# Decoder block: self-attention, eight cross-attention turns and a routed feed-forward

A Trainium2 kernel in raw Bass, and a series of changes to it. Each change is traced through the code, then its result is given.

The kernel runs two halves of 1024 tokens, eight 128-token tiles each, through self-attention, eight cross-attention turns and a feed-forward stage with top-two routing, adding each stage's result to `x` in SBUF. SP loads tokens, context and weight pieces and stores the result. ScalarE and Pool or VectorE split operands into high and low float32r parts, and TensorE multiplies them in three products into the PSUM banks `acc` and `y`. VectorE, ScalarE and Pool share normalisation, softmax and routing. All order across engines comes from counting semaphores: `Count` records a starting value and the increments per stage, and `Place.at` turns "k completions in this stage, turn and half" into a threshold.

## The inputs

The reference program's inputs, by name, type and shape:

~~~text
x: float32 [32, 64, 512]
ctx_4096: float32 [32, 64, 512]
mask_1x1xSxS2_ff0: float32 [1, 1, 64, 64]
L0_attn_wq: float32 [512, 512]
L0_attn_wk: float32 [512, 128]
L0_attn_wv: float32 [512, 128]
L0_attn_wo: float32 [512, 512]
L0_xattn_Wq: float32 [4096, 512]
L0_xattn_Wk: float32 [1024, 512]
L0_xattn_Wv: float32 [1024, 512]
L0_xattn_Wo: float32 [512, 4096]
L0_xattn_q_norm_w: float32 [128]
L0_xattn_k_norm_w: float32 [128]
L0_ffn_gate_w: float32 [512, 8]
L0_ffn_up_w: float32 [512, 1024]
L0_ffn_down_w: float32 [1024, 512]
L0_ffn_fc1_w: float32 [512, 256]
L0_ffn_fc2_w: float32 [256, 512]
L0_ffn_expert_w: float32 [256, 256]
L0_ffn_ln_gamma: float32 [512]
L0_ffn_ln_beta: float32 [512]
~~~

## The kernel

This version passes the check below. Parts that the changes do not touch are left out, as marked.

~~~python
from contextlib import ExitStack
import numpy as np
import concourse.bass as bass
from concourse import mybir
F32 = mybir.dt.float32
FR = mybir.dt.float32r
ALU = mybir.AluOpType
ACT = mybir.ActivationFunctionType
AX_X = mybir.AxisListType.X
P = 128
D = 512
KC = D // P
SEQ = 64
BATCH = 32
HALVES = 2
HALF = BATCH * SEQ // HALVES
NT = HALF // P
NSEQ = HALF // SEQ
NG = 8
REP = 4
HD1 = 16
HD2 = 128
INNER = 1024
LAT = 256
NE = 8
EPS = 1e-5
COLS = 512
UNITS1 = NSEQ * 2
CHUNKS = NT // 2
# ... lines 30 to 32 left out
LEAD = 2
PRING = 4
W_KV, W_Q, W_O, W_OT = 0, 1024, 3072, 5120
W_H = 4096
class Count:
    def __init__(self, sem, n0, n1, n2, n3, by=1):
        self.sem, self.n0, self.n1, self.n2, self.n3, self.by = sem, n0, n1, n2, n3, by
class Place:
    def __init__(self, stage, half, turn=None):
        self.stage, self.half, self.turn = stage, half, turn
    def at(self, c, k):
        value = c.n0 + k
        if self.stage > 1:
            value += c.n1
        if self.stage > 2:
            value += NG * c.n2
        value = self.half * (c.by * (c.n1 + NG * c.n2 + c.n3)) + c.by * value
        if self.stage == 2 and c.n2:
            value = value + self.turn * (c.by * c.n2)
        return value
def decoder_block(nc, x_in, ctx_in, mask_in, w_self, w_cross, qn_in, kn_in, w_ffn,
                  f1g_in, expt_in, fc2_in, gamma_in, beta_in, out):
    with ExitStack() as stack:
        def sb(name, shape, dt=F32):
            return stack.enter_context(nc.sbuf_tensor(name, shape, dt))
        def bank(name):
            return stack.enter_context(nc.psum_tensor(name, [P, COLS], F32))
        credited = []
        def count(name, n0, n1, n2, n3, by=1):
            c = Count(stack.enter_context(nc.semaphore(name)), n0, n1, n2, n3, by)
            if n0:
                credited.append(c)
            return c
        x = sb("x", [P, NT, D])
        xn_hi, xn_lo = sb("xn_hi", [P, KC, HALF], FR), sb("xn_lo", [P, KC, HALF], FR)
        cx_hi, cx_lo = sb("cx_hi", [P, KC, HALF], FR), sb("cx_lo", [P, KC, HALF], FR)
        dn_hi = cx_hi[:].rearrange("p k t -> p (k t)")
        dn_lo = cx_lo[:].rearrange("p k t -> p (k t)")
        w_hi, w_lo = sb("w_hi", [P, 6144], FR), sb("w_lo", [P, 6144], FR)
# ... lines 72 to 83 left out
        xn = sb("xn", [P, 2, D])
        w23_hi, w23_lo = sb("w23_hi", [P, 2, D], FR), sb("w23_lo", [P, 2, D], FR)
        f1g_hi, f1g_lo = sb("f1g_hi", [P, KC, LAT + NE], FR), sb("f1g_lo", [P, KC, LAT + NE], FR)
        gamma, beta = sb("gamma", [P, D]), sb("beta", [P, D])
        latt_hi, latt_lo = sb("latt_hi", [P, 2, 2 * P], FR), sb("latt_lo", [P, 2, 2 * P], FR)
        scrap = sb("scrap", [P, 2])
        squares = sb("squares", [P, 2, REP, P], mybir.dt.bfloat16)
        ident = sb("ident", [P, P])
        causal, mask = sb("causal", [P, SEQ]), sb("mask", [P, SEQ])
        gsel = sb("gsel", [P, NG])
        qkn = sb("qkn", [P, 4])
        mhalf = sb("mhalf", [P, 16])
        bn = sb("bn", [P, NT, 6])
# ... lines 97 to 121 left out
        y = [bank("y0"), bank("y1")]
        const_step = count("const_step", 0, 0, 0, 0)
        const_ld, const_made, wqk_made, w23_rdy, w23_hi_done, w23_lo_done, f1g_hi_done, f1g_lo_done = (
            count(n, 0, 0, 0, 0) for n in ("const_ld", "const_made", "wqk_made", "w23_rdy", "w23_hi_done",
                                           "w23_lo_done", "f1g_hi_done", "f1g_lo_done"))
        x_ld = [count(f"x_ld{i}", 0, 1, 0, 0, by=16) for i in range(4)]
        x_st = [count(f"x_st{i}", 1, 0, 0, 1, by=16) for i in range(NT)]
        ctx_ld = [count(f"ctx_ld{i}", 0, NT // 2, 0, 0, by=16) for i in range(2)]
        w_ld = [count(f"w_ld{i}", 0, 3, 3, 4, by=16) for i in range(2)]
        w_hi_done = count("w_hi_done", 0, 6, 6, 8)
        w_lo_done = count("w_lo_done", 2, 6, 6, 8)
        zone_clear = count("zone_clear", 0, 2, 0, 0)
        acc_rdy = count("acc_rdy", 1, ACC1, ACC2, ACC3)
        acc_free = [count(f"acc_free{i}", 1, ACC1 // 2, ACC2 // 2, ACC3 // 2) for i in range(2)]
        ctx_hi_done = count("ctx_hi_done", 0, NT, 0, 0)
        ln_bn, ln_aggr, ln_veps, ln_rstd, ln_xn, ln_hi_done = (
            count(n, 0, 2 * NT, 0, NT) for n in ("ln_bn", "ln_aggr", "ln_veps", "ln_rstd", "ln_xn", "ln_hi_done"))
        kv_act = count("kv_act", 0, 0, 4, 0)
        k_ve, k_rs, k_nrm = (count(n, 0, 0, 1, 0) for n in ("k_ve", "k_rs", "k_nrm"))
        q_ve, q_rs, q_nrm = (count(n, 0, 0, CHUNKS, 0) for n in ("q_ve", "q_rs", "q_nrm"))
        kbd_done = count("kbd_done", 0, NSEQ, 0, 0)
        vbd_done = count("vbd_done", 0, NSEQ, 0, 0)
        pv_done = count("pv_done", 0, UNITS1, 0, 0)
        ot_rdy = count("ot_rdy", 0, 0, NT, 0)
        sc_rdy, s_add, s_max, s_sub, s_exp, s_sum, s_rec, s_nrm, pt_rdy, pt_done = (
            count(n, 1, UNITS1, CHUNKS, 0) for n in ("sc_rdy", "s_add", "s_max", "s_sub", "s_exp", "s_sum",
                                                     "s_rec", "s_nrm", "pt_rdy", "pt_done"))
        ot_hi_done = count("ot_hi_done", 0, NT, NT, 0)
        ot_lo_done = count("ot_lo_done", 2, NT, NT, 0)
        y_rdy = count("y_rdy", 1, NT, NT, NT)
        y_free = count("y_free", 2, NT, NT, NT)
        hsq_done, ht_hi_done, ht_lo_done = (
            count(n, 0, 0, 0, 4 * CHUNKS) for n in ("hsq_done", "ht_hi_done", "ht_lo_done"))
        latt_hi_done = count("latt_hi_done", 0, 0, 0, CHUNKS)
        top_done, route_done, y_bn, y_aggr, y_ve, y_rs, xb_done, x_out = (
            count(n, 0, 0, 0, NT) for n in ("top_done", "route_done", "y_bn", "y_aggr", "y_ve", "y_rs",
                                            "xb_done", "x_out"))
        block = stack.enter_context(nc.Block())
        A1_CTX, A1_LN1, A1_KV, A1_Q, A1_KT, A1_LN2 = 0, NT, 2 * NT, 2 * NT + 4, 3 * NT + 4, 3 * NT + 6
# ... lines 161 to 164 left out
        PIECES = [(W_KV, 512), (W_KV + 512, 512), (W_Q, 1024), (W_Q + 1024, 1024), (W_O, 1024), (W_O + 1024, 1024)]
        def piece_target(stage_no, n, part):
            if stage_no < 3:
                at, width = PIECES[n]
                return (w_hi, w_lo)[part][:, at:at + width], width
            if n < 4:
                return (dn_hi, dn_lo)[part][:, n * 1024:(n + 1) * 1024], 1024
            return (w_hi, w_lo)[part][:, (n - 4) * 1024:(n - 3) * 1024], 1024
        def evacuated(eng, at, n):
            eng.wait_ge(acc_free[n % 2].sem, at(acc_free[n % 2], n // 2 + 1))
        def tile_of(a, i):
            return a[:, :, i * P:(i + 1) * P]
        def carry_wait_dve():
            nc.vector.memset(scrap[:, 0:1], 0.0)
        def carry_wait_pool():
            nc.gpsimd.tensor_tensor(scrap[:, 1:2], mhalf[:, 0:1], mhalf[:, 0:1], ALU.mult)
        def blocks(columns):
            return columns[:].rearrange("p (k t) -> p k t", k=4)
        def by_sequence(columns):
            return columns.rearrange("p (b h q) -> p b h q", b=2, h=REP)
        def by_head(columns):
            return columns.rearrange("p (h b q) -> p b h q", b=2, h=REP)
        def spread(small, count_, width):
            return small.unsqueeze(2).to_broadcast([P, count_, width])
        def own_block(r, g2):
            base = vbd[g2 * SEQ:(g2 + 1) * SEQ, r, 0, g2 * HD1:(g2 + 1) * HD1]
            return bass.AP(tensor=base.tensor, offset=base.offset, ap=[base.ap[0], [P + 2 * HD1, 4], [1, HD1]])
        @block.sync
        def _(sp):
            for c in credited:
                sp.sem_inc(c.sem, c.n0 * c.by)
            sp.dma_start(qkn[:, 0:1], qn_in).then_inc(const_ld.sem, 16)
            sp.dma_start(qkn[:, 1:2], kn_in).then_inc(const_ld.sem, 16)
            sp.dma_start(mask[0:SEQ, :], mask_in).then_inc(const_ld.sem, 16)
            sp.dma_start(mask[SEQ:P, :], mask_in).then_inc(const_ld.sem, 16)
            sp.dma_start(f1g_raw, f1g_in).then_inc(const_ld.sem, 16)
            sp.dma_start(expt_raw, expt_in).then_inc(const_ld.sem, 16)
            sp.dma_start(fc2_raw, fc2_in).then_inc(const_ld.sem, 16)
            sp.dma_start(gamma[:], gamma_in.to_broadcast([P, D])).then_inc(const_ld.sem, 16)
            sp.dma_start(beta[:], beta_in.to_broadcast([P, D])).then_inc(const_ld.sem, 16)
            def load_piece(at, source, n):
                sp.wait_ge(w_lo_done.sem, at(w_lo_done, n - 1))
                width = source.shape[-1]
                sp.dma_start(stage[:, n % 2, 0:width], source).then_inc(w_ld[n % 2].sem, 16)
            def load_attention_pieces(at, source, which):
                for n in which:
                    column, width = PIECES[n]
                    load_piece(at, source[:, column:column + width], n)
            with sp.Fori(0, HALVES) as half:
                at = Place(1, half).at
                x_half = x_in[bass.ds(half, 1)].rearrange("o t p d -> (o p) t d")
                c_half = ctx_in[bass.ds(half, 1)].rearrange("o t p d -> (o p) t d")
                def load_ctx(i):
                    if i < 2:
                        sp.wait_ge(acc_rdy.sem, at(acc_rdy, 0))
                    else:
                        sp.wait_ge(acc_rdy.sem, at(acc_rdy, A1_CTX + i - 1))
                    sp.dma_start(ctile[:, i % 2, :], c_half[:, i, :]).then_inc(ctx_ld[i % 2].sem, 16)
                def load_x(i):
                    for t in (2 * i, 2 * i + 1):
                        sp.wait_ge(x_st[t].sem, at(x_st[t], 0))
                    sp.dma_start(x[:, 2 * i:2 * i + 2, :], x_half[:, 2 * i:2 * i + 2, :]).then_inc(x_ld[i].sem, 16)
                load_ctx(0)
                load_ctx(1)
                load_x(0)
                load_x(1)
                load_ctx(2)
                load_ctx(3)
                load_x(2)
                load_x(3)
                load_attention_pieces(at, w_self, range(2))
                for i in range(4, NT):
                    load_ctx(i)
                load_attention_pieces(at, w_self, range(2, 6))
                with sp.Fori(0, NG) as turn:
                    load_attention_pieces(Place(2, half, turn).at,
                                          w_cross[bass.ds(turn, 1)].rearrange("o p n -> (o p) n"), range(6))
                at = Place(3, half).at
                for n in range(8):
                    load_piece(at, w_ffn[n], n)
                out_half = out[bass.ds(half, 1)].rearrange("o t p d -> (o p) t d")
                for t in range(NT):
                    sp.wait_ge(x_out.sem, at(x_out, t + 1))
                    sp.dma_start(out_half[:, t, :], x[:, t, :]).then_inc(x_st[t].sem, 16)
            for t in range(NT):
                sp.wait_ge(x_st[t].sem, 16 * (HALVES + 1))
        @block.tensor
        def _(pe):
            def split_mm(target, l_hi, l_lo, r_hi, r_lo, first, last):
                nc.tensor.matmul(target, l_hi, r_hi, start=first, stop=False)
                nc.tensor.matmul(target, l_hi, r_lo, start=False, stop=False)
                return nc.tensor.matmul(target, l_lo, r_hi, start=False, stop=last)
            def acc_bank(at, n):
                pe.wait_ge(acc_free[n % 2].sem, at(acc_free[n % 2], n // 2))
                return acc[n % 2]
            def pieces_split(at, n):
                pe.wait_ge(w_hi_done.sem, at(w_hi_done, n))
                pe.wait_ge(w_lo_done.sem, at(w_lo_done, n))
            def transpose_tile(at, n, source):
                to = acc_bank(at, n)
                for k in range(4):
                    ins = nc.tensor.transpose(to[:, k * P:(k + 1) * P], source[:, k * P:(k + 1) * P], ident[:])
                ins.then_inc(acc_rdy.sem, 1)
            def layernorm_tiles(at, base, first):
                for i in range(NT):
                    pe.wait_ge(ln_xn.sem, at(ln_xn, first + i + 1))
                    transpose_tile(at, base + i, xn[:, i % 2, :])
            def project_kv(at, base, a_hi, a_lo):
                pieces_split(at, 2)
                for m in range(NT // 2):
                    to = acc_bank(at, base + m)
                    for t in range(2):
                        i = 2 * m + t
                        for k in range(KC):
                            w = slice(W_KV + k * 256, W_KV + (k + 1) * 256)
                            ins = split_mm(to[:, t * 256:(t + 1) * 256],
                                           a_hi[:, k, i * P:(i + 1) * P], a_lo[:, k, i * P:(i + 1) * P],
                                           w_hi[:, w], w_lo[:, w], k == 0, k == KC - 1)
                    ins.then_inc(acc_rdy.sem, 1)
            def transpose_keys(at, base):
                keys = kraw[:].rearrange("p t d -> p (t d)")
                for m in range(2):
                    transpose_tile(at, base + m, keys[:, m * COLS:(m + 1) * COLS])
            def transpose_probs(at, u):
                pe.wait_ge(s_nrm.sem, at(s_nrm, u + 1))
                pe.wait_ge(pt_done.sem, at(pt_done, u))
                for k in range(4):
                    ins = nc.tensor.transpose(pt[:, k * P:(k + 1) * P], prob[:, u % PRING, k * P:(k + 1) * P], ident[:])
                ins.then_inc(pt_rdy.sem, 1)
            def project_out(at, i):
                pe.wait_ge(ot_hi_done.sem, at(ot_hi_done, i + 1))
                pe.wait_ge(ot_lo_done.sem, at(ot_lo_done, i + 1))
                pe.wait_ge(y_free.sem, at(y_free, i - 1))
                if i == 0:
                    pieces_split(at, 6)
                hi, lo = (blocks(o[:, i % 2, :]) for o in (ot_hi, ot_lo))
                for h in range(REP):
                    w = slice(W_O + h * D, W_O + (h + 1) * D)
                    ins = split_mm(y[i % 2][:], hi[:, h], lo[:, h], w_hi[:, w], w_lo[:, w], h == 0, h == REP - 1)
                ins.then_inc(y_rdy.sem, 1)
# ... lines 305 to 313 left out
            with pe.Fori(0, HALVES) as half:
# ... lines 315 to 323 left out
                for s in range(2):
                    for r in range(REP):
                        n = s * REP + r
                        to = acc_bank(at, A1_Q + n)
                        for k in range(KC):
                            w = slice(W_Q + k * D + r * P, W_Q + k * D + (r + 1) * P)
                            ins = split_mm(to[:], w_hi[:, w], w_lo[:, w],
                                           xn_hi[:, k, s * COLS:(s + 1) * COLS], xn_lo[:, k, s * COLS:(s + 1) * COLS],
                                           k == 0, k == KC - 1)
                        ins.then_inc(acc_rdy.sem, 1)
                transpose_keys(at, A1_KT)
                def scores1(u):
                    b, rp = u // 2, u % 2
                    if u == 0:
                        evacuated(pe, at, A1_Q + 6)
                        evacuated(pe, at, A1_Q + 7)
                    pe.wait_ge(kbd_done.sem, at(kbd_done, b + 1))
                    pe.wait_ge(s_add.sem, at(s_add, u))
                    nc.tensor.matmul(sc[:], q1t[:, b, 2 * rp:2 * rp + 2, :].rearrange("p r q -> p (r q)"),
                                     kbd[:, b % 2].rearrange("p g k -> p (g k)"), start=True, stop=True
                                     ).then_inc(sc_rdy.sem, 1)
                def values1(u):
                    b, rp = u // 2, u % 2
                    i = b // 2
                    pe.wait_ge(pt_done.sem, at(pt_done, u + 1))
                    pe.wait_ge(vbd_done.sem, at(vbd_done, b + 1))
                    if u % 4 == 0:
                        pe.wait_ge(ot_lo_done.sem, at(ot_lo_done, i - 1))
                    column = (b % 2) * 256 + rp * P
                    for k in range(4):
                        ins = nc.tensor.matmul(ot[i % 2][:, column:column + P], vbd[:, b % 2, k, :],
                                               probt[:, u % 2, k * P:(k + 1) * P], start=k == 0, stop=k == 3)
                    ins.then_inc(pv_done.sem, 1)
# ... lines 357 to 368 left out
                with pe.Fori(0, NG) as turn:
                    at = Place(2, half, turn).at
                    def queries(i):
                        to = acc_bank(at, A2_QP[i])
                        for k in range(KC):
                            w = slice(W_Q + k * D, W_Q + (k + 1) * D)
                            ins = split_mm(to[:], xn_hi[:, k, i * P:(i + 1) * P], xn_lo[:, k, i * P:(i + 1) * P],
                                           w_hi[:, w], w_lo[:, w], k == 0, k == KC - 1)
                        ins.then_inc(acc_rdy.sem, 1)
                    def transpose_queries(c):
                        pe.wait_ge(q_nrm.sem, at(q_nrm, c + 1))
                        for i in (2 * c, 2 * c + 1):
                            transpose_tile(at, A2_QT[i], qraw[:, i % 4].rearrange("p h d -> p (h d)"))
                    def scores2(c):
                        evacuated(pe, at, A2_QT[2 * c])
                        evacuated(pe, at, A2_QT[2 * c + 1])
                        pe.wait_ge(s_add.sem, at(s_add, c))
                        for t in range(2):
                            for j in range(2):
                                for b in range(2):
                                    column = ((t * 2 + j) * 2 + b) * SEQ
                                    token = t * P + b * SEQ
                                    ins = nc.tensor.matmul(
                                        sc[:, column:column + SEQ],
                                        q2t[:, c % 2, t, b, 2 * j:2 * j + 2, :].rearrange("p h q -> p (h q)"),
                                        kt[:, 2 * c * P + token:2 * c * P + token + SEQ], start=True, stop=True)
                        ins.then_inc(sc_rdy.sem, 1)
                    def values2(c):
                        pe.wait_ge(pt_done.sem, at(pt_done, c + 1))
                        for t in range(2):
                            i = 2 * c + t
                            pe.wait_ge(ot_lo_done.sem, at(ot_lo_done, i - 1))
                            for b in range(2):
                                ins = nc.tensor.matmul(ot[t][:, b * 256:(b + 1) * 256], vpad[:, i, b, :],
                                                       probt[:, c % 2, t * 256:(t + 1) * 256], start=True, stop=True)
                            ins.then_inc(ot_rdy.sem, 1)
                    for b in range(2):
                        pe.wait_ge(acc_free[b].sem, at(acc_free[b], 0))
                    project_kv(at, A2_KV, cx_hi, cx_lo)
                    pieces_split(at, 4)
# ... lines 409 to 473 left out
        def _(act):
# ... lines 475 to 494 left out
            def transposed_hi(at, n, target, done):
                act.wait_ge(acc_rdy.sem, at(acc_rdy, n + 1))
                nc.scalar.copy(target, blocks(acc[n % 2])).then_inc(done.sem, 1)
            def exps(at, u):
                act.wait_ge(s_sub.sem, at(s_sub, u + 1))
                nc.scalar.activation(prob[:, u % PRING, :], prob[:, u % PRING, :], ACT.Exp).then_inc(s_exp.sem, 1)
            def evacuate_probs(at, u):
                act.wait_ge(pt_rdy.sem, at(pt_rdy, u + 1))
                nc.scalar.copy(probt[:, u % 2, :], pt[:]).then_inc(pt_done.sem, 1)
            def output_hi(i):
                nc.scalar.copy(by_head(ot_hi[:, i % 2, :]), by_sequence(ot[i % 2][:])).then_inc(ot_hi_done.sem, 1)
# ... lines 506 to 512 left out
            with act.Fori(0, HALVES) as half:
# ... lines 514 to 541 left out
                def spread_values(b):
                    if b == 0:
                        act.wait_ge(zone_clear.sem, at(zone_clear, 1))
                        evacuated(act, at, A1_KV + 2)
                        evacuated(act, at, A1_KV + 3)
                    if b >= 2:
                        act.wait_ge(pv_done.sem, at(pv_done, 2 * b - 2))
                    rows = slice((b % 2) * SEQ, (b % 2 + 1) * SEQ)
                    values = vraw[rows, b // 2, :].rearrange("p (i g d) -> p g i d", i=4, g=2)
                    for g2 in range(2):
                        ins = nc.scalar.copy(own_block(b % 2, g2), values[:, g2])
                    ins.then_inc(vbd_done.sem, 1)
# ... lines 554 to 569 left out
                with act.Fori(0, NG) as turn:
                    at = Place(2, half, turn).at
                    def evacuate_queries(i):
                        n = A2_QP[i]
                        act.wait_ge(acc_rdy.sem, at(acc_rdy, n + 1))
                        nc.scalar.copy(qraw[:, i % 4], blocks(acc[n % 2]))
                        for h in range(REP):
                            ins = nc.scalar.activation(squares[:, n % 2, h, :], acc[n % 2][:, h * P:(h + 1) * P],
                                                       ACT.Square,
                                                       accum_out=qss[:, (i // 2) % 2, i % 2, h:h + 1])
                        ins.then_inc(acc_free[n % 2].sem, 1)
                    def evacuate_transposed_queries(c):
                        for t in range(2):
                            n = A2_QT[2 * c + t]
                            act.wait_ge(acc_rdy.sem, at(acc_rdy, n + 1))
                            nc.scalar.copy(q2t[:, c % 2, t],
                                           acc[n % 2][:].rearrange("p (h b q) -> p b h q", h=REP, b=2)
                                           ).then_inc(acc_free[n % 2].sem, 1)
                    def outputs_hi(c):
                        for i in (2 * c, 2 * c + 1):
                            act.wait_ge(ot_rdy.sem, at(ot_rdy, i + 1))
                            output_hi(i)
                    for n in range(4):
                        split_piece(at, 2, n)
                    for m in range(NT // 2):
                        n = A2_KV + m
                        act.wait_ge(acc_rdy.sem, at(acc_rdy, n + 1))
                        kv = acc[n % 2][:].rearrange("p (t c) -> p t c", t=2)
                        nc.scalar.copy(kraw[:, 2 * m:2 * m + 2, :], kv[:, :, 0:P])
                        for t in range(2):
                            ins = nc.scalar.activation(squares[:, n % 2, t, :], kv[:, t, 0:P], ACT.Square,
                                                       accum_out=kss[:, 2 * m + t:2 * m + t + 1])
                        ins.then_inc(kv_act.sem, 1)
                    for i in range(4):
                        evacuate_queries(i)
                    for m in range(2):
                        n = A2_KT + m
                        act.wait_ge(acc_rdy.sem, at(acc_rdy, n + 1))
                        nc.scalar.mul(kt[:, m * COLS:(m + 1) * COLS], acc[n % 2][:], qkn[:, 2:3]
                                      ).then_inc(acc_free[n % 2].sem, 1)
                    evacuate_transposed_queries(0)
                    split_piece(at, 2, 4)
# ... lines 612 to 636 left out
                for n in range(4, 8):
                    split_piece(at, 3, n)
                for q in range(CHUNKS):
                    def rectify(m):
                        n = A3_UP + 7 * q + m
                        act.wait_ge(acc_rdy.sem, at(acc_rdy, n + 1))
                        nc.scalar.activation(relu[:, m % 2, :], acc[n % 2][:], ACT.Relu
                                             ).then_inc(acc_free[n % 2].sem, 1)
                    def hidden_hi(m):
                        act.wait_ge(hsq_done.sem, at(hsq_done, 4 * q + m + 1))
                        nc.scalar.copy(ht_hi[:, 2 * m:2 * m + 2, :].rearrange("p f t -> p (f t)"), hsq[:, m % 2, :]
                                       ).then_inc(ht_hi_done.sem, 1)
                    rectify(0)
                    rectify(1)
# ... lines 651 to 656 left out
                    n = A3_LATT + 7 * q
                    act.wait_ge(acc_rdy.sem, at(acc_rdy, n + 1))
                    nc.scalar.copy(latt_hi[:].rearrange("p l t -> p (l t)"), acc[n % 2][:]).then_inc(latt_hi_done.sem, 1)
        @block.vector
        def _(dve):
            def rest(target, whole, high):
                return nc.vector.tensor_tensor(target, whole, high.bitcast(F32), ALU.subtract)
            def transposed_lo(at, n, hi, lo, done, k):
                dve.wait_ge(done.sem, at(done, k))
                rest(lo, blocks(acc[n % 2]), hi).then_inc(acc_free[n % 2].sem, 1)
            def statistics(at, first, i):
                nc.vector.bn_stats(bn[:, i, :], x[:, i, :]).then_inc(ln_bn.sem, 1)
                dve.wait_ge(ln_bn.sem, at(ln_bn, first + i + 1))
                carry_wait_dve()
                nc.vector.bn_aggr(mv[:, i, :], bn[:, i, :]).then_inc(ln_aggr.sem, 1)
                dve.wait_ge(ln_aggr.sem, at(ln_aggr, first + i + 1))
                nc.vector.tensor_scalar(veps[:, i:i + 1], mv[:, i, 1:2], EPS, None, ALU.add).then_inc(ln_veps.sem, 1)
            def normalise(at, first, base, i):
                dve.wait_ge(ln_rstd.sem, at(ln_rstd, first + i + 1))
                if i >= 2:
                    dve.wait_ge(acc_rdy.sem, at(acc_rdy, base + i - 1))
                nc.vector.tensor_scalar(xn[:, i % 2, :], x[:, i, :], mv[:, i, 0:1], rstd[:, i:i + 1],
                                        ALU.subtract, ALU.mult).then_inc(ln_xn.sem, 1)
            def layernorm(at, first, base, before=lambda i: None):
                for i in range(NT + 1):
                    if i < NT:
                        normalise(at, first, base, i)
                    if i >= 1:
                        transposed_lo(at, base + i - 1, tile_of(xn_hi, i - 1), tile_of(xn_lo, i - 1),
                                      ln_hi_done, first + i)
                    before(i + 2)
            def add_and_max(at, u, added):
                dve.wait_ge(sc_rdy.sem, at(sc_rdy, u + 1))
                grouped = prob[:, u % PRING, :].rearrange("p (g k) -> p g k", g=8)
                nc.vector.tensor_tensor(grouped, sc[:].rearrange("p (g k) -> p g k", g=8),
                                        added[:].unsqueeze(1).to_broadcast([P, 8, SEQ]), ALU.add).then_inc(s_add.sem, 1)
                dve.wait_ge(s_add.sem, at(s_add, u + 1))
                nc.vector.tensor_reduce(pmax[:, u % PRING, :], grouped, AX_X, ALU.max).then_inc(s_max.sem, 1)
            def sums(at, u):
                dve.wait_ge(s_exp.sem, at(s_exp, u + 1))
                nc.vector.tensor_reduce(psum_[:, u % PRING, :],
                                        prob[:, u % PRING, :].rearrange("p (g k) -> p g k", g=8),
                                        AX_X, ALU.add).then_inc(s_sum.sem, 1)
                dve.wait_ge(s_sum.sem, at(s_sum, u + 1))
                nc.vector.reciprocal(prec[:, u % PRING, :], psum_[:, u % PRING, :]).then_inc(s_rec.sem, 1)
            def output_lo(at, i):
                dve.wait_ge(ot_hi_done.sem, at(ot_hi_done, i + 1))
                rest(by_head(ot_lo[:, i % 2, :]), by_sequence(ot[i % 2][:]), by_head(ot_hi[:, i % 2, :])).then_inc(ot_lo_done.sem, 1)
            def update_x(at, i):
                dve.wait_ge(y_rdy.sem, at(y_rdy, i + 1))
                nc.vector.tensor_tensor(x[:, i, :], y[i % 2][:], x[:, i, :], ALU.add).then_inc(y_free.sem, 1)
            dve.wait_ge(const_ld.sem, 16 * 9)
            dve.wait_ge(const_made.sem, 1)
            nc.vector.tensor_scalar(qkn[:, 2:3], qkn[:, 0:1], qkn[:, 1:2], HD2 ** -0.5, ALU.mult, ALU.mult
                                    ).then_inc(wqk_made.sem, 1)
            for l in range(2):
                dve.wait_ge(w23_hi_done.sem, l + 1)
                rest(w23_lo[:, l, :], y[l][:], w23_hi[:, l, :]).then_inc(w23_lo_done.sem, 1)
            with dve.Fori(0, HALVES) as half:
# ... lines 716 to 721 left out
                def spread_keys(b):
                    if b == 0:
                        evacuated(dve, at, A1_KT)
                        evacuated(dve, at, A1_KT + 1)
                    if b >= 2:
                        dve.wait_ge(sc_rdy.sem, at(sc_rdy, 2 * b - 2))
                    nc.vector.tensor_tensor(kbd[:, b % 2], kt[:, b * SEQ:(b + 1) * SEQ].unsqueeze(1).to_broadcast(
                        [P, NG, SEQ]), spread(gsel[:], NG, SEQ), ALU.mult).then_inc(kbd_done.sem, 1)
# ... lines 730 to 748 left out
                    def query_variance(c):
                        evacuated(dve, at, A2_QP[2 * c])
                        evacuated(dve, at, A2_QP[2 * c + 1])
                        nc.vector.tensor_scalar(qve[:, c % 2, :], qss[:, c % 2].rearrange("p t h -> p (t h)"),
                                                1.0 / HD2, EPS, ALU.mult, ALU.add).then_inc(q_ve.sem, 1)
                    def scale_queries(c):
                        dve.wait_ge(q_rs.sem, at(q_rs, c + 1))
                        t = 2 * (c % 2)
                        q = qraw[:, t:t + 2].rearrange("p t h d -> p (t h) d")
                        nc.vector.tensor_tensor(q, q, spread(qrs[:, c % 2, :], 2 * REP, HD2), ALU.mult
                                                ).then_inc(q_nrm.sem, 1)
                    def outputs_lo(c):
                        output_lo(at, 2 * c)
                        output_lo(at, 2 * c + 1)
                    def updates_x(c):
                        update_x(at, 2 * c)
                        update_x(at, 2 * c + 1)
# ... lines 766 to 803 left out
                at = Place(3, half).at
                dve.wait_ge(y_free.sem, at(y_free, 0))
                statistics(at, 0, 0)
                statistics(at, 0, 1)
                layernorm(at, 0, A3_LN, lambda i: statistics(at, 0, i) if i < NT else None)
                for q in range(CHUNKS):
                    def square(m):
                        evacuated(dve, at, A3_UP + 7 * q + m)
                        if 4 * q + m >= 2:
                            dve.wait_ge(ht_lo_done.sem, at(ht_lo_done, 4 * q + m - 1))
                        nc.vector.tensor_tensor(hsq[:, m % 2, :], relu[:, m % 2, :], relu[:, m % 2, :], ALU.mult
                                                ).then_inc(hsq_done.sem, 1)
                    def hidden_lo(m):
                        dve.wait_ge(ht_hi_done.sem, at(ht_hi_done, 4 * q + m + 1))
                        rest(ht_lo[:, 2 * m:2 * m + 2, :].rearrange("p f t -> p (f t)"), hsq[:, m % 2, :],
                             ht_hi[:, 2 * m:2 * m + 2, :].rearrange("p f t -> p (f t)")).then_inc(ht_lo_done.sem, 1)
                    square(0)
                    square(1)
# ... lines 822 to 827 left out
                    for t in range(2):
                        n = A3_LAT + 7 * q + t
                        i = 2 * q + t
                        dve.wait_ge(acc_rdy.sem, at(acc_rdy, n + 1))
                        carry_wait_dve()
                        nc.vector.max(top8[:, t, :], acc[n % 2][:, LAT:LAT + NE]).then_inc(top_done.sem, 1)
                        dve.wait_ge(top_done.sem, at(top_done, i + 1))
                        nc.vector.tensor_tensor(route[:, t:t + 1], top8[:, t, 0:1], top8[:, t, 1:2], ALU.add
                                                ).then_inc(route_done.sem, 1)
                        dve.wait_ge(route_done.sem, at(route_done, i + 1))
                        nc.vector.tensor_scalar(latn[:, t, :], acc[n % 2][:, 0:LAT], route[:, t:t + 1], None, ALU.mult
                                                ).then_inc(acc_free[n % 2].sem, 1)
                    n = A3_LATT + 7 * q
                    dve.wait_ge(latt_hi_done.sem, at(latt_hi_done, q + 1))
                    rest(latt_lo[:].rearrange("p l t -> p (l t)"), acc[n % 2][:],
                         latt_hi[:].rearrange("p l t -> p (l t)")).then_inc(acc_free[n % 2].sem, 1)
                    for t in range(2):
                        i = 2 * q + t
                        dve.wait_ge(y_rdy.sem, at(y_rdy, i + 1))
                        nc.vector.bn_stats(ybn[:, t, :], y[t][:]).then_inc(y_bn.sem, 1)
                        dve.wait_ge(y_bn.sem, at(y_bn, i + 1))
                        carry_wait_dve()
                        nc.vector.bn_aggr(ymv[:, t, :], ybn[:, t, :]).then_inc(y_aggr.sem, 1)
                        dve.wait_ge(y_aggr.sem, at(y_aggr, i + 1))
                        nc.vector.tensor_scalar(yve[:, t:t + 1], ymv[:, t, 1:2], EPS, None, ALU.add
                                                ).then_inc(y_ve.sem, 1)
                        if i >= 2:
                            dve.wait_ge(x_out.sem, at(x_out, i - 1))
                        nc.vector.scalar_tensor_tensor(znorm[:, t, :], y[t][:], ymv[:, t, 0:1], gamma[:],
                                                       ALU.subtract, ALU.mult).then_inc(y_free.sem, 1)
                        dve.wait_ge(y_free.sem, at(y_free, i + 1))
                        dve.wait_ge(y_rs.sem, at(y_rs, i + 1))
                        dve.wait_ge(xb_done.sem, at(xb_done, i + 1))
                        nc.vector.scalar_tensor_tensor(x[:, i, :], znorm[:, t, :], yrs[:, t:t + 1], x[:, i, :],
                                                       ALU.mult, ALU.add).then_inc(x_out.sem, 1)
        @block.gpsimd
        def _(pool):
            def split_piece(at, stage_no, n):
                pool.wait_ge(w_hi_done.sem, at(w_hi_done, n + 1))
                high, width = piece_target(stage_no, n, 0)
                low, _ = piece_target(stage_no, n, 1)
                nc.gpsimd.tensor_tensor(low, stage[:, n % 2, 0:width], high.bitcast(F32), ALU.subtract
                                        ).then_inc(w_lo_done.sem, 1)
            def rsqrt(target, source, width):
                return nc.gpsimd.tensor_tensor(target, source, mhalf[:, 0:width], ALU.pow)
            def layernorm_rstd(at, first, i):
                pool.wait_ge(ln_veps.sem, at(ln_veps, first + i + 1))
                rsqrt(rstd[:, i:i + 1], veps[:, i:i + 1], 1).then_inc(ln_rstd.sem, 1)
            def subtract_max(at, u):
                pool.wait_ge(s_max.sem, at(s_max, u + 1))
                pr = prob[:, u % PRING, :].rearrange("p (g k) -> p g k", g=8)
                nc.gpsimd.tensor_tensor(pr, pr, spread(pmax[:, u % PRING, :], 8, SEQ), ALU.subtract
                                        ).then_inc(s_sub.sem, 1)
            def normalise_probs(at, u):
                pool.wait_ge(s_rec.sem, at(s_rec, u + 1))
                pr = prob[:, u % PRING, :].rearrange("p (g k) -> p g k", g=8)
                nc.gpsimd.tensor_tensor(pr, pr, spread(prec[:, u % PRING, :], 8, SEQ), ALU.mult).then_inc(s_nrm.sem, 1)
            steps = [0]
            def made(ins):
                steps[0] += 1
                ins.then_inc(const_step.sem, 1)
                pool.wait_ge(const_step.sem, steps[0])
            made(nc.gpsimd.memset(ident[:], 0.0))
            made(nc.gpsimd.affine_select(out=ident[:], in_=ident[:], compare_op=ALU.not_equal, fill=1.0, base=0,
# ... lines 892 to 899 left out
                                         pattern=[[-HD1, NG]], channel_multiplier=1))
            made(nc.gpsimd.affine_select(out=gsel[:], in_=gsel[:], compare_op=ALU.is_ge, fill=0.0, base=HD1 - 1,
                                         pattern=[[HD1, NG]], channel_multiplier=-1))
            made(nc.gpsimd.memset(scrap[:, 1:2], 0.0))
            nc.gpsimd.memset(mhalf[:], -0.5).then_inc(const_made.sem, 1)
            pool.wait_ge(const_made.sem, 1)
            pool.wait_ge(const_ld.sem, 16 * 9)
            pool.wait_ge(f1g_hi_done.sem, 1)
            nc.gpsimd.tensor_tensor(f1g_lo[:], f1g_raw, f1g_hi[:].bitcast(F32), ALU.subtract).then_inc(f1g_lo_done.sem, 1)
            with pool.Fori(0, HALVES) as half:
                at = Place(1, half).at
                pool.wait_ge(y_rdy.sem, at(y_rdy, 0))
                carry_wait_pool()
                nc.gpsimd.memset(zone[:, 0:1024], 0.0).then_inc(zone_clear.sem, 1)
                for i in range(NT):
                    layernorm_rstd(at, 0, i)
# ... lines 916 to 922 left out
                for i in range(NT):
                    layernorm_rstd(at, NT, i)
                pool.wait_ge(pv_done.sem, at(pv_done, UNITS1))
                carry_wait_pool()
                nc.gpsimd.memset(zone[:], 0.0).then_inc(zone_clear.sem, 1)
                with pool.Fori(0, NG) as turn:
                    at = Place(2, half, turn).at
                    def query_rsqrt(c):
                        pool.wait_ge(q_ve.sem, at(q_ve, c + 1))
                        rsqrt(qrs[:, c % 2, :], qve[:, c % 2, :], 2 * REP).then_inc(q_rs.sem, 1)
                    for n in range(4):
                        split_piece(at, 2, n)
# ... lines 935 to 963 left out
def kernel(**inputs):
# ... lines 965 to 967 left out
    def by_partition(w):
        return w.reshape(-1, P, w.shape[-1]).transpose(1, 0, 2)
    def flat(w):
        return w.reshape(P, -1)
# ... lines 972 to 1006 left out
    args = [nc.dram_tensor(k, v.shape, mybir.dt.from_np(v.dtype), kind="ExternalInput").ap() for k, v in arrays.items()]
    out = nc.dram_tensor("out_x", (HALVES, NT, P, D), F32, kind="ExternalOutput").ap()
# ... lines 1009 to 1012 left out
~~~

## The check

Each version is built for the chip and then run in the instruction-level simulator with its race detector on. The run must end, and the outputs must be finite and agree with the reference within bounds. A version can fail by a data race (a PSUM bank conflict among them), a semaphore race, a deadlock, NaN or inf, wrong values, a read of memory that it has not written, or a refusal by the build. The simulator fills memory that was never written with NaN and refuses most reads of bytes that still belong to an earlier tile.

## Change 1, to the kernel above

~~~diff
--- before.py
+++ after.py
@@ -222,7 +222,7 @@
                     sp.dma_start(ctile[:, i % 2, :], c_half[:, i, :]).then_inc(ctx_ld[i % 2].sem, 16)
                 def load_x(i):
                     for t in (2 * i, 2 * i + 1):
-                        sp.wait_ge(x_st[t].sem, at(x_st[t], 0))
+                        sp.wait_ge(x_st[t].sem, half * 16)
                     sp.dma_start(x[:, 2 * i:2 * i + 2, :], x_half[:, 2 * i:2 * i + 2, :]).then_inc(x_ld[i].sem, 16)
                 load_ctx(0)
                 load_ctx(1)
@@ -247,7 +247,7 @@
                     sp.wait_ge(x_out.sem, at(x_out, t + 1))
                     sp.dma_start(out_half[:, t, :], x[:, t, :]).then_inc(x_st[t].sem, 16)
             for t in range(NT):
-                sp.wait_ge(x_st[t].sem, 16 * (HALVES + 1))
+                sp.wait_ge(x_st[t].sem, 16 * HALVES)
         @block.tensor
         def _(pe):
             def split_mm(target, l_hi, l_lo, r_hi, r_lo, first, last):
~~~

The change makes `load_x` wait for `half * 16` on `x_st[t]` instead of `at(x_st[t], 0)`, and lowers the final wait on each `x_st[t]` to `16 * HALVES`. Two things are to be checked: whether `load_x` in the second half overwrites `x` only after the first half's store of that tile has landed, and whether the final `x_st` wait covers the last half's stores.

`x_st` is declared with `n0` = 1, `n3` = 1 and `by=16`, and SP first credits each `x_st[t]` with 16. In the second half `half * 16` is 16, which the credit alone meets, so the wait in `load_x` asks for no store. The store and the load of a tile are both 128-partition copies on SP's queue. The Trainium skill's page "DMA: Bandwidth & Descriptors" states that within one queue of one engine an earlier descriptor has finished reading when a later one completes. That order, not the wait, is all that protects the store's read of `x`; its landing is no longer demanded.

The final wait asks for `16 * HALVES` = 32. Each `x_st[t]` receives 16 from the credit, 16 from the first half's store and 16 from the second half's, 48 in all. The value 32 is reached by the credit and the first store.

No later line waits on `x_st`, since `load_x` precedes the stores in the loop body. For all `NT` = 8 tiles the program can end with the second half's store still in flight, and no engine is ordered behind it.

Verdict: it fails with a semaphore race.

Result: the version failed with a semaphore race.

~~~text
SemaphoreRace: The program ends on core 0 but no engine of the core is ordered after these semaphore increments. Wait for each on core 0 before the program ends (a plain Pool drain also waits for Pool's own DMAs):
  semaphore $113 x_st0: SP (I-301) (incremented it to 48)
  semaphore $114 x_st1: SP (I-305) (incremented it to 48)
  semaphore $115 x_st2: SP (I-309) (incremented it to 48)
  semaphore $116 x_st3: SP (I-313) (incremented it to 48)
  semaphore $117 x_st4: SP (I-317) (incremented it to 48)
  semaphore $118 x_st5: SP (I-321) (incremented it to 48)
  semaphore $119 x_st6: SP (I-325) (incremented it to 48)
  semaphore $120 x_st7: SP (I-329) (incremented it to 48)
~~~

## Change 2, to the kernel above

~~~diff
--- before.py
+++ after.py
@@ -851,8 +851,6 @@
                         dve.wait_ge(y_aggr.sem, at(y_aggr, i + 1))
                         nc.vector.tensor_scalar(yve[:, t:t + 1], ymv[:, t, 1:2], EPS, None, ALU.add
                                                 ).then_inc(y_ve.sem, 1)
-                        if i >= 2:
-                            dve.wait_ge(x_out.sem, at(x_out, i - 1))
                         nc.vector.scalar_tensor_tensor(znorm[:, t, :], y[t][:], ymv[:, t, 0:1], gamma[:],
                                                        ALU.subtract, ALU.mult).then_inc(y_free.sem, 1)
                         dve.wait_ge(y_free.sem, at(y_free, i + 1))
@@ -903,6 +901,8 @@
             made(nc.gpsimd.memset(scrap[:, 1:2], 0.0))
             nc.gpsimd.memset(mhalf[:], -0.5).then_inc(const_made.sem, 1)
             pool.wait_ge(const_made.sem, 1)
+            nc.gpsimd.memset(scrap[:, 1:2], 0.0).then_inc(w_lo_done.sem, 1)
+            pool.wait_ge(w_lo_done.sem, 1)
             pool.wait_ge(const_ld.sem, 16 * 9)
             pool.wait_ge(f1g_hi_done.sem, 1)
             nc.gpsimd.tensor_tensor(f1g_lo[:], f1g_raw, f1g_hi[:].bitcast(F32), ALU.subtract).then_inc(f1g_lo_done.sem, 1)
~~~

The change drops the `x_out` wait before the `znorm` write and adds a startup Pool memset of `scrap` that increments `w_lo_done` and is waited for. Two things are to be checked: whether `znorm[:, t, :]` is rewritten only after the earlier `x_out` instruction has read it, and whether every `w_lo_done` wait in `load_piece` and `pieces_split` still stands for the split it names.

The last reader of `znorm[:, t, :]` before tile `i` is the `x_out` instruction of tile `i - 2`, also on VectorE. Between it and the rewrite stand `nc.vector.bn_stats(ybn[:, t, :], y[t][:])` and a wait for `y_bn` at `i + 1`, which only that later instruction reaches. VectorE's queue is strict FIFO, so the reader lies behind this wait and the rewrite stays ordered.

`w_lo_done` keeps `n0` = 2 and SP still credits 2. The memset adds a third increment that `Place.at` does not count. `load_piece` for piece 2 asks for 2 + 1 = 3, met with no split done; `pieces_split(at, 2)` asks for 4, met after one split. Both are one short.

The new `pool.wait_ge(w_lo_done.sem, 1)` breaks sooner. SP's credit of 2 and Pool's memset of 1 have no order between them, and either one satisfies 1, so the wait does not stand for the memset. Pool meets it in its startup, whereas SP loads piece 2 only inside its loop, after the context loads up to tile 7.

Verdict: it fails with a semaphore race.

Result: the version failed with a semaphore race.

~~~text
SemaphoreRace: Pool (I-5619) waits for semaphore $126 w_lo_done >= 1, which can be met by SP (I-60) (incremented it to 2) and also by Pool (I-5616) (incremented it to 3): on hardware the wait may pass after either.
~~~

## Change 3, to the kernel above

~~~diff
--- before.py
+++ after.py
@@ -57,12 +57,8 @@
             return stack.enter_context(nc.sbuf_tensor(name, shape, dt))
         def bank(name):
             return stack.enter_context(nc.psum_tensor(name, [P, COLS], F32))
-        credited = []
         def count(name, n0, n1, n2, n3, by=1):
-            c = Count(stack.enter_context(nc.semaphore(name)), n0, n1, n2, n3, by)
-            if n0:
-                credited.append(c)
-            return c
+            return Count(stack.enter_context(nc.semaphore(name)), n0, n1, n2, n3, by)
         x = sb("x", [P, NT, D])
         xn_hi, xn_lo = sb("xn_hi", [P, KC, HALF], FR), sb("xn_lo", [P, KC, HALF], FR)
         cx_hi, cx_lo = sb("cx_hi", [P, KC, HALF], FR), sb("cx_lo", [P, KC, HALF], FR)
@@ -125,14 +121,14 @@
             count(n, 0, 0, 0, 0) for n in ("const_ld", "const_made", "wqk_made", "w23_rdy", "w23_hi_done",
                                            "w23_lo_done", "f1g_hi_done", "f1g_lo_done"))
         x_ld = [count(f"x_ld{i}", 0, 1, 0, 0, by=16) for i in range(4)]
-        x_st = [count(f"x_st{i}", 1, 0, 0, 1, by=16) for i in range(NT)]
+        x_st = [count(f"x_st{i}", 0, 0, 0, 1, by=16) for i in range(NT)]
         ctx_ld = [count(f"ctx_ld{i}", 0, NT // 2, 0, 0, by=16) for i in range(2)]
         w_ld = [count(f"w_ld{i}", 0, 3, 3, 4, by=16) for i in range(2)]
         w_hi_done = count("w_hi_done", 0, 6, 6, 8)
-        w_lo_done = count("w_lo_done", 2, 6, 6, 8)
+        w_lo_done = count("w_lo_done", 1, 6, 6, 8)
         zone_clear = count("zone_clear", 0, 2, 0, 0)
-        acc_rdy = count("acc_rdy", 1, ACC1, ACC2, ACC3)
-        acc_free = [count(f"acc_free{i}", 1, ACC1 // 2, ACC2 // 2, ACC3 // 2) for i in range(2)]
+        acc_rdy = count("acc_rdy", 0, ACC1, ACC2, ACC3)
+        acc_free = [count(f"acc_free{i}", 0, ACC1 // 2, ACC2 // 2, ACC3 // 2) for i in range(2)]
         ctx_hi_done = count("ctx_hi_done", 0, NT, 0, 0)
         ln_bn, ln_aggr, ln_veps, ln_rstd, ln_xn, ln_hi_done = (
             count(n, 0, 2 * NT, 0, NT) for n in ("ln_bn", "ln_aggr", "ln_veps", "ln_rstd", "ln_xn", "ln_hi_done"))
@@ -144,12 +140,12 @@
         pv_done = count("pv_done", 0, UNITS1, 0, 0)
         ot_rdy = count("ot_rdy", 0, 0, NT, 0)
         sc_rdy, s_add, s_max, s_sub, s_exp, s_sum, s_rec, s_nrm, pt_rdy, pt_done = (
-            count(n, 1, UNITS1, CHUNKS, 0) for n in ("sc_rdy", "s_add", "s_max", "s_sub", "s_exp", "s_sum",
+            count(n, 0, UNITS1, CHUNKS, 0) for n in ("sc_rdy", "s_add", "s_max", "s_sub", "s_exp", "s_sum",
                                                      "s_rec", "s_nrm", "pt_rdy", "pt_done"))
         ot_hi_done = count("ot_hi_done", 0, NT, NT, 0)
-        ot_lo_done = count("ot_lo_done", 2, NT, NT, 0)
-        y_rdy = count("y_rdy", 1, NT, NT, NT)
-        y_free = count("y_free", 2, NT, NT, NT)
+        ot_lo_done = count("ot_lo_done", 1, NT, NT, 0)
+        y_rdy = count("y_rdy", 0, NT, NT, NT)
+        y_free = count("y_free", 1, NT, NT, NT)
         hsq_done, ht_hi_done, ht_lo_done = (
             count(n, 0, 0, 0, 4 * CHUNKS) for n in ("hsq_done", "ht_hi_done", "ht_lo_done"))
         latt_hi_done = count("latt_hi_done", 0, 0, 0, CHUNKS)
@@ -191,8 +187,6 @@
             return bass.AP(tensor=base.tensor, offset=base.offset, ap=[base.ap[0], [P + 2 * HD1, 4], [1, HD1]])
         @block.sync
         def _(sp):
-            for c in credited:
-                sp.sem_inc(c.sem, c.n0 * c.by)
             sp.dma_start(qkn[:, 0:1], qn_in).then_inc(const_ld.sem, 16)
             sp.dma_start(qkn[:, 1:2], kn_in).then_inc(const_ld.sem, 16)
             sp.dma_start(mask[0:SEQ, :], mask_in).then_inc(const_ld.sem, 16)
@@ -247,7 +241,7 @@
                     sp.wait_ge(x_out.sem, at(x_out, t + 1))
                     sp.dma_start(out_half[:, t, :], x[:, t, :]).then_inc(x_st[t].sem, 16)
             for t in range(NT):
-                sp.wait_ge(x_st[t].sem, 16 * (HALVES + 1))
+                sp.wait_ge(x_st[t].sem, 16 * HALVES)
         @block.tensor
         def _(pe):
             def split_mm(target, l_hi, l_lo, r_hi, r_lo, first, last):
@@ -705,6 +699,8 @@
             def update_x(at, i):
                 dve.wait_ge(y_rdy.sem, at(y_rdy, i + 1))
                 nc.vector.tensor_tensor(x[:, i, :], y[i % 2][:], x[:, i, :], ALU.add).then_inc(y_free.sem, 1)
+            nc.vector.memset(ybn[:, 0, 0:1], 0.0).then_inc(ot_lo_done.sem, 1)
+            nc.vector.memset(ybn[:, 1, 0:1], 0.0).then_inc(y_free.sem, 1)
             dve.wait_ge(const_ld.sem, 16 * 9)
             dve.wait_ge(const_made.sem, 1)
             nc.vector.tensor_scalar(qkn[:, 2:3], qkn[:, 0:1], qkn[:, 1:2], HD2 ** -0.5, ALU.mult, ALU.mult
@@ -903,6 +899,8 @@
             made(nc.gpsimd.memset(scrap[:, 1:2], 0.0))
             nc.gpsimd.memset(mhalf[:], -0.5).then_inc(const_made.sem, 1)
             pool.wait_ge(const_made.sem, 1)
+            nc.gpsimd.memset(scrap[:, 1:2], 0.0).then_inc(w_lo_done.sem, 1)
+            pool.wait_ge(w_lo_done.sem, 1)
             pool.wait_ge(const_ld.sem, 16 * 9)
             pool.wait_ge(f1g_hi_done.sem, 1)
             nc.gpsimd.tensor_tensor(f1g_lo[:], f1g_raw, f1g_hi[:].bitcast(F32), ALU.subtract).then_inc(f1g_lo_done.sem, 1)
~~~

The change removes the `sem_inc` credits, lowers each nonzero `n0` by one, adjusts the final `x_st` wait, and adds startup memsets that increment `ot_lo_done`, `y_free` and `w_lo_done` once each. Two things are to be checked: whether every `Place.at` threshold still demands the same real completions, and whether the three memset increments arrive without depending on a wait that needs them.

With the credits gone, a counter with `n0` = 0 starts at 0 and `at` asks for exactly `k` completions: `acc_bank` asks for `n // 2` releases, `load_x` for `half * 16`, and the final wait for 32, two stores of 16. `w_lo_done`, `ot_lo_done` and `y_free` keep `n0` = 1 and receive 1 from a memset, so a threshold of 1 + `k` again means `k` real completions. The smallest `k` is -1, for piece 0 or tile 0, and gives 0. In stage 3 of the first half `at(y_free, 0)` is 1 + 8 + 64 = 73, one memset and 72 calls of `update_x`. The `half` term contains no `n0`, so the second half shifts alike.

The two `ybn` memsets precede VectorE's first wait, `dve.wait_ge(const_ld.sem, 16 * 9)`. Pool's memset follows waits on `const_step` and `const_made`, which Pool itself raises. Its own wait for `w_lo_done` at 1 has a single source, since the splits that also increment it come later in Pool's program. `bn_stats` rewrites the touched `ybn` elements before `bn_aggr` reads them.

Verdict: it passes the check.

Result: the version passed the check.

## Change 4, on top of change 3

~~~diff
--- before.py
+++ after.py
@@ -216,7 +216,7 @@
                     sp.dma_start(ctile[:, i % 2, :], c_half[:, i, :]).then_inc(ctx_ld[i % 2].sem, 16)
                 def load_x(i):
                     for t in (2 * i, 2 * i + 1):
-                        sp.wait_ge(x_st[t].sem, at(x_st[t], 0))
+                        sp.wait_ge(x_st[t].sem, half * 16)
                     sp.dma_start(x[:, 2 * i:2 * i + 2, :], x_half[:, 2 * i:2 * i + 2, :]).then_inc(x_ld[i].sem, 16)
                 load_ctx(0)
                 load_ctx(1)
@@ -805,8 +805,6 @@
                 for q in range(CHUNKS):
                     def square(m):
                         evacuated(dve, at, A3_UP + 7 * q + m)
-                        if 4 * q + m >= 2:
-                            dve.wait_ge(ht_lo_done.sem, at(ht_lo_done, 4 * q + m - 1))
                         nc.vector.tensor_tensor(hsq[:, m % 2, :], relu[:, m % 2, :], relu[:, m % 2, :], ALU.mult
                                                 ).then_inc(hsq_done.sem, 1)
                     def hidden_lo(m):
@@ -847,8 +845,6 @@
                         dve.wait_ge(y_aggr.sem, at(y_aggr, i + 1))
                         nc.vector.tensor_scalar(yve[:, t:t + 1], ymv[:, t, 1:2], EPS, None, ALU.add
                                                 ).then_inc(y_ve.sem, 1)
-                        if i >= 2:
-                            dve.wait_ge(x_out.sem, at(x_out, i - 1))
                         nc.vector.scalar_tensor_tensor(znorm[:, t, :], y[t][:], ymv[:, t, 0:1], gamma[:],
                                                        ALU.subtract, ALU.mult).then_inc(y_free.sem, 1)
                         dve.wait_ge(y_free.sem, at(y_free, i + 1))
~~~

The change writes the `load_x` threshold as `half * 16` and removes two VectorE waits, on `ht_lo_done` in `square` and on `x_out` before the `znorm` write. Two things are to be checked: whether `square` overwrites `hsq[:, m % 2, :]` only after `hidden_hi` and `hidden_lo` have read it, and whether `znorm[:, t, :]` is rewritten only after its earlier reader is ordered before it.

`hsq[:, m % 2, :]` is written by `square(m)` and read by `hidden_hi(m)` on ScalarE and `hidden_lo(m)` on VectorE; `square(m + 2)` reuses the slot. `hidden_lo(0)` waits for `ht_hi_done`, so ScalarE's read is over before it starts. The only signal of `hidden_lo(0)` itself is `ht_lo_done`. In the version it starts from, `square(2)` waited for `ht_lo_done` at count 2 - 1 = 1, so `hidden_lo(0)` stands earlier in VectorE's program.

Now `square(2)` waits only for `acc_free`, raised by `rectify(2)`, which waits only for `acc_rdy`. Neither depends on `hidden_lo(0)`. The write of `hsq[:, 0, :]` is unordered against that Vector read of the same slot. The same-engine failures measured on VectorE are reads after writes; this write after a read breaks the race detector's rule.

The `znorm` rewrite for tile `i` still follows the `y_bn` wait on `bn_stats` of tile `i`, which is queued behind the `x_out` of tile `i - 2` on the strict FIFO Vector queue. With `n0` = 0, `half * 16` equals `at(x_st[t], 0)`. Neither adds a fault.

Verdict: it fails with a data race.

Result: the version failed with a data race.

~~~text
RaceCondition: Single-core race (core 0)
WRITE(qb) without proper synchronization with prior op READ(qb) which is DVE instruction #720, but this WRITE is only synchronized with DVE instructions through #718.
Prior Instruction I-5236 : DVE TensorTensor wait:S[ht_hi_done]>=R[DVE_tmp_5233] out=[dt.float32r@w_lo_set+4096:[[6144, 128], [1, 512]]] in=[dt.float32@qb_set+1024:[[4096, 128], [1, 512]], dt.float32@w_hi_set+4096:[[6144, 128], [1, 512]]] op=AluOpType.subtract  update:S[ht_lo_done]++1
Current Instruction I-5240 : DVE TensorTensor wait:S[acc_free0]>=R[DVE_tmp_5237] out=[dt.float32@qb_set+1024:[[4096, 128], [1, 512]]] in=[dt.float32@qb_set:[[4096, 128], [1, 512]], dt.float32@qb_set:[[4096, 128], [1, 512]]] op=AluOpType.mult  update:S[hsq_done]++1
~~~

## Change 5, on top of change 3

~~~diff
--- before.py
+++ after.py
@@ -216,7 +216,7 @@
                     sp.dma_start(ctile[:, i % 2, :], c_half[:, i, :]).then_inc(ctx_ld[i % 2].sem, 16)
                 def load_x(i):
                     for t in (2 * i, 2 * i + 1):
-                        sp.wait_ge(x_st[t].sem, at(x_st[t], 0))
+                        sp.wait_ge(x_st[t].sem, half * 16)
                     sp.dma_start(x[:, 2 * i:2 * i + 2, :], x_half[:, 2 * i:2 * i + 2, :]).then_inc(x_ld[i].sem, 16)
                 load_ctx(0)
                 load_ctx(1)
@@ -847,8 +847,6 @@
                         dve.wait_ge(y_aggr.sem, at(y_aggr, i + 1))
                         nc.vector.tensor_scalar(yve[:, t:t + 1], ymv[:, t, 1:2], EPS, None, ALU.add
                                                 ).then_inc(y_ve.sem, 1)
-                        if i >= 2:
-                            dve.wait_ge(x_out.sem, at(x_out, i - 1))
                         nc.vector.scalar_tensor_tensor(znorm[:, t, :], y[t][:], ymv[:, t, 0:1], gamma[:],
                                                        ALU.subtract, ALU.mult).then_inc(y_free.sem, 1)
                         dve.wait_ge(y_free.sem, at(y_free, i + 1))
~~~

The change writes the `load_x` threshold on `x_st[t]` as `half * 16` and removes the `x_out` wait before the `znorm` write. Two things are to be checked: whether `znorm[:, t, :]` is rewritten only after the `x_out` instruction two tiles earlier has read it, and whether `half * 16` makes `load_x` wait for the previous half's store of the same tile.

For tile `i` the slot is `t = i % 2`, and its earlier reader is the `scalar_tensor_tensor` that raised `x_out` for tile `i - 2`. Both that reader and the rewrite run on VectorE. Between them VectorE issues `bn_stats(ybn[:, t, :], y[t][:])`, waits for `y_bn` at `i + 1`, issues `bn_aggr` and waits for `y_aggr` at `i + 1`. Those counts are reached only when these later Vector instructions of tile `i` complete. The Trainium skill's page "VectorE: DVE Perf Modes" describes the drain after each op, and the Vector queue is strict FIFO. The `y_bn` wait thus places the reader of tile `i - 2` behind it, before `znorm[:, t, :]` is written.

`x_st` has `n0` = 0, `n3` = 1 and `by=16`, so `at(x_st[t], 0)` is `half * 16 * 1 + 0`, the value now written out. In the first half it is 0 and there is no store to await. In the second it is 16. Only the first half's store of tile `t` can supply it, with its full 16, because the second store of that tile is issued after `load_x` in SP's program. The overwrite waits for the landed store.

Verdict: it passes the check.

Result: the version passed the check.

## Change 6, on top of change 5

~~~diff
--- before.py
+++ after.py
@@ -83,7 +83,6 @@
         gamma, beta = sb("gamma", [P, D]), sb("beta", [P, D])
         latt_hi, latt_lo = sb("latt_hi", [P, 2, 2 * P], FR), sb("latt_lo", [P, 2, 2 * P], FR)
         scrap = sb("scrap", [P, 2])
-        squares = sb("squares", [P, 2, REP, P], mybir.dt.bfloat16)
         ident = sb("ident", [P, P])
         causal, mask = sb("causal", [P, SEQ]), sb("mask", [P, SEQ])
         gsel = sb("gsel", [P, NG])
@@ -146,8 +145,8 @@
         ot_lo_done = count("ot_lo_done", 1, NT, NT, 0)
         y_rdy = count("y_rdy", 0, NT, NT, NT)
         y_free = count("y_free", 1, NT, NT, NT)
-        hsq_done, ht_hi_done, ht_lo_done = (
-            count(n, 0, 0, 0, 4 * CHUNKS) for n in ("hsq_done", "ht_hi_done", "ht_lo_done"))
+        relu_done, hsq_done, ht_hi_done, ht_lo_done = (
+            count(n, 0, 0, 0, 4 * CHUNKS) for n in ("relu_done", "hsq_done", "ht_hi_done", "ht_lo_done"))
         latt_hi_done = count("latt_hi_done", 0, 0, 0, CHUNKS)
         top_done, route_done, y_bn, y_aggr, y_ve, y_rs, xb_done, x_out = (
             count(n, 0, 0, 0, NT) for n in ("top_done", "route_done", "y_bn", "y_aggr", "y_ve", "y_rs",
@@ -325,6 +324,8 @@
                                            xn_hi[:, k, s * COLS:(s + 1) * COLS], xn_lo[:, k, s * COLS:(s + 1) * COLS],
                                            k == 0, k == KC - 1)
                         ins.then_inc(acc_rdy.sem, 1)
+                evacuated(pe, at, A1_KV + 2)
+                evacuated(pe, at, A1_KV + 3)
                 transpose_keys(at, A1_KT)
                 def scores1(u):
                     b, rp = u // 2, u % 2
@@ -376,6 +377,9 @@
                     def scores2(c):
                         evacuated(pe, at, A2_QT[2 * c])
                         evacuated(pe, at, A2_QT[2 * c + 1])
+                        if c == 0:
+                            evacuated(pe, at, A2_KT)
+                            evacuated(pe, at, A2_KT + 1)
                         pe.wait_ge(s_add.sem, at(s_add, c))
                         for t in range(2):
                             for j in range(2):
@@ -389,6 +393,9 @@
                         ins.then_inc(sc_rdy.sem, 1)
                     def values2(c):
                         pe.wait_ge(pt_done.sem, at(pt_done, c + 1))
+                        if c == 0:
+                            evacuated(pe, at, A2_KV + 2)
+                            evacuated(pe, at, A2_KV + 3)
                         for t in range(2):
                             i = 2 * c + t
                             pe.wait_ge(ot_lo_done.sem, at(ot_lo_done, i - 1))
@@ -568,8 +575,8 @@
                         act.wait_ge(acc_rdy.sem, at(acc_rdy, n + 1))
                         nc.scalar.copy(qraw[:, i % 4], blocks(acc[n % 2]))
                         for h in range(REP):
-                            ins = nc.scalar.activation(squares[:, n % 2, h, :], acc[n % 2][:, h * P:(h + 1) * P],
-                                                       ACT.Square,
+                            head = acc[n % 2][:, h * P:(h + 1) * P]
+                            ins = nc.scalar.activation(head, head, ACT.Square,
                                                        accum_out=qss[:, (i // 2) % 2, i % 2, h:h + 1])
                         ins.then_inc(acc_free[n % 2].sem, 1)
                     def evacuate_transposed_queries(c):
@@ -591,7 +598,7 @@
                         kv = acc[n % 2][:].rearrange("p (t c) -> p t c", t=2)
                         nc.scalar.copy(kraw[:, 2 * m:2 * m + 2, :], kv[:, :, 0:P])
                         for t in range(2):
-                            ins = nc.scalar.activation(squares[:, n % 2, t, :], kv[:, t, 0:P], ACT.Square,
+                            ins = nc.scalar.activation(kv[:, t, 0:P], kv[:, t, 0:P], ACT.Square,
                                                        accum_out=kss[:, 2 * m + t:2 * m + t + 1])
                         ins.then_inc(kv_act.sem, 1)
                     for i in range(4):
@@ -634,8 +641,7 @@
                     def rectify(m):
                         n = A3_UP + 7 * q + m
                         act.wait_ge(acc_rdy.sem, at(acc_rdy, n + 1))
-                        nc.scalar.activation(relu[:, m % 2, :], acc[n % 2][:], ACT.Relu
-                                             ).then_inc(acc_free[n % 2].sem, 1)
+                        nc.scalar.activation(relu[:, m % 2, :], acc[n % 2][:], ACT.Relu).then_inc(relu_done.sem, 1)
                     def hidden_hi(m):
                         act.wait_ge(hsq_done.sem, at(hsq_done, 4 * q + m + 1))
                         nc.scalar.copy(ht_hi[:, 2 * m:2 * m + 2, :].rearrange("p f t -> p (f t)"), hsq[:, m % 2, :]
@@ -804,9 +810,7 @@
                 layernorm(at, 0, A3_LN, lambda i: statistics(at, 0, i) if i < NT else None)
                 for q in range(CHUNKS):
                     def square(m):
-                        evacuated(dve, at, A3_UP + 7 * q + m)
-                        if 4 * q + m >= 2:
-                            dve.wait_ge(ht_lo_done.sem, at(ht_lo_done, 4 * q + m - 1))
+                        dve.wait_ge(relu_done.sem, at(relu_done, 4 * q + m + 1))
                         nc.vector.tensor_tensor(hsq[:, m % 2, :], relu[:, m % 2, :], relu[:, m % 2, :], ALU.mult
                                                 ).then_inc(hsq_done.sem, 1)
                     def hidden_lo(m):
~~~

The change squares in place in `acc` instead of into `squares`, makes `rectify` increment a new `relu_done` that `square` awaits, drops the `ht_lo_done` wait, and adds `evacuated` waits on TensorE. Two things are to be checked: whether `acc_free` still receives every increment that later `acc_bank` calls count on, and whether each in-place square follows all reads of the unsquared columns.

`acc_bank` for accumulator `n` asks for `n // 2` releases of `acc_free[n % 2]`. `rectify` used to give one for `A3_UP + 7 * q + m`; it now raises only `relu_done`, and `square` raises only `hsq_done`. Four releases per `q` are gone, 16 per half, so the bank for `A3_UP + 2` waits for a release of `A3_UP` that never comes. That fault lies in stage 3, after all eight turns.

The in-place squares are reached earlier, in the first turn. For `m` = 0, `nc.scalar.copy(kraw[:, 2 * m:2 * m + 2, :], kv[:, :, 0:P])` reads columns `0:P` of both token tiles from `acc[n % 2]`. It raises no semaphore. The next ScalarE instruction squares `kv[:, 0, 0:P]` and writes the result over the same PSUM columns, with no wait between them.

The Trainium skill's page "ScalarE: Activation LUTs" measures back-to-back ACTIVATEs overlapping by about 93 ns, so the square can start before the copy has finished. The write into that bank is unordered against the copy's read of the unsquared keys, a data race. `evacuate_queries` repeats the pattern later in the turn.

Verdict: it fails with a data race.

Result: the version failed with a data race.

~~~text
RaceCondition: Single-core race (core 0)
WRITE(acc0) without proper synchronization with prior op READ(acc0) which is Activation instruction #160, but this WRITE is only synchronized with Activation instructions through #157.
Prior Instruction I-3684 : ACT TensorCopy wait:S[acc_rdy]>=R[Activation_tmp_3681] out=[dt.float32@kraw_set:[[1024, 128], [1, 256]]] in=[dt.float32@acc0_set:[[512, 128], [256, 2], [1, 128]]] 
Current Instruction I-3685 : ACT Activation out=[dt.float32@acc0_set:[[512, 128], [1, 128]], dt.float32@kss_set:[[8, 128], [1, 1]]] in=[dt.float32@acc0_set:[[512, 128], [1, 128]], 0, 1, 0] func=ActivationFunctionType.Square 
~~~
